# A change to a kernel

A Trainium2 kernel in Tile. Each change is traced through the code before it is run; then its result is given, and at the end why.

## The kernel

This version passes the check below. Lines that stand in the diff are not repeated here, as marked.

~~~python
# ... lines 1 to 4 stand in the diff
from concourse.bass import ds
from concourse.masks import make_identity
from concourse._compat import with_exitstack
F32 = mybir.dt.float32
I32 = mybir.dt.int32
AF = mybir.ActivationFunctionType
ALU = mybir.AluOpType
AX = mybir.AxisListType
PSUM = bass.MemoryType.PSUM
DRAM = bass.MemoryType.DRAM
P = 128
D = 128
GT = 8
GE = GT * P
W = 128
# ... lines 20 to 26 stand in the diff
    tc: tile.TileContext,
    n_edges: int,
    x: bass.AP,
# ... lines 30 to 35 stand in the diff
    we1: bass.AP,
    be1: bass.AP,
    we2: bass.AP,
    be2: bass.AP,
    wn1: bass.AP,
    bn1: bass.AP,
    wn2: bass.AP,
    bn2: bass.AP,
    out: bass.AP,
):
    nc = tc.nc
    N = x.shape[0]
    EF = ef_t.shape[0]
    NT = src_t.shape[1]
# ... lines 50 to 330 stand in the diff
    from concourse.bass_utils import run_bass_kernel_spmd
    a = {k: np.asarray(v) for k, v in inputs.items()}
    n_edges = a["src"].shape[0]
    pad = -n_edges % GE
    def by_tile(v, fill):
        return np.pad(v, (0, pad), constant_values=fill).reshape(-1, P).T
    arrays = {
        "x": a["x"],
# ... lines 339 to 344 stand in the diff
        "we1": a["L1_gnn_We1"],
        "be1": a["L1_gnn_be1"].reshape(-1, 1),
        "we2": a["L1_gnn_We2"],
        "be2": a["L1_gnn_be2"].reshape(1, -1),
        "wn1": a["L1_gnn_Wn1"],
        "bn1": a["L1_gnn_bn1"].reshape(-1, 1),
        "wn2": a["L1_gnn_Wn2"],
        "bn2": a["L1_gnn_bn2"].reshape(1, -1),
    }
    arrays = {f"in_{k}": np.ascontiguousarray(v) for k, v in arrays.items()}
    nc = bacc.Bacc("TRN2", target_bir_lowering=False, num_devices=1)
    args = [
        nc.dram_tensor(k, v.shape, mybir.dt.from_np(v.dtype), kind="ExternalInput").ap()
        for k, v in arrays.items()
    ]
    args.append(nc.dram_tensor("out_x", a["x"].shape, F32, kind="ExternalOutput").ap())
    with tile.TileContext(nc) as tc:
        kernel_body(tc, n_edges, *args)
    r = run_bass_kernel_spmd(nc, [arrays], core_ids=[0])
    return r.results[0]["out_x"]
~~~

## The check

Each version is built for the chip and then run in the instruction-level simulator with its race detector on. The run must end, and the outputs must be finite and agree with the reference within bounds. A version can fail by a data race, a semaphore race, a deadlock, NaN or inf, wrong values, a read of memory that it has not written, or a refusal by the build. The simulator fills memory that was never written with NaN and refuses most reads of bytes that still belong to an earlier tile. Tile gives a tile its slot at its first write; tiles of one tag take their slots in the order in which the code first writes them, while other ready work may be reordered; a deadlock over slots is found when the kernel is built.

## Change 1, to the kernel above

~~~diff
--- before.py
+++ after.py
@@ -1,4 +1,4 @@
-from contextlib import ExitStack, nullcontext
+from contextlib import ExitStack
 import concourse.bass as bass
 import concourse.tile as tile
 from concourse import mybir
@@ -20,7 +20,32 @@
 WG = 512
 GL = 4
 NB = 4
+HB = 6
+OB = 3
+EB = 2
+SLACK = 3 * GE // 2
 EPS = 1e-5
+def batches_of(n_nodes):
+    batches = []
+    n0 = 0
+    while n0 < n_nodes:
+        nt = min(NB, (n_nodes - n0) // P)
+        rows = P if nt else n_nodes - n0
+        nt = max(nt, 1)
+        batches.append((n0, rows, nt))
+        n0 += rows * nt
+    return batches
+def last_groups(n_nodes, n_edges):
+    ng = -(-n_edges // GE)
+    ends = [n0 + rows * nt for n0, rows, nt in batches_of(n_nodes)]
+    return [min(ng - 1, -(-(end * n_edges // n_nodes + SLACK) // GE)) for end in ends]
+def starts_needed(n_nodes, n_edges):
+    ng = -(-n_edges // GE)
+    need = [0] * ng
+    for (n0, rows, nt), e in zip(batches_of(n_nodes), last_groups(n_nodes, n_edges)):
+        for g in range(e + 1, ng):
+            need[g] = n0 + rows * nt
+    return need
 @with_exitstack
 def kernel_body(
     ctx: ExitStack,
@@ -30,6 +55,7 @@
     src_t: bass.AP,
     dst_t: bass.AP,
     ef_t: bass.AP,
+    need: bass.AP,
     w_rel_t: bass.AP,
     w_root_t: bass.AP,
     b_rel: bass.AP,
@@ -50,281 +76,556 @@
     NG = NT // GT
     NW = -(-N // WG)
     assert NG <= 512 and N + W <= NW * WG
-    batches = []
-    n0 = 0
-    while n0 < N:
-        nt = min(NB, (N - n0) // P)
-        rows = P if nt else N - n0
-        nt = max(nt, 1)
-        batches.append((n0, rows, nt))
-        n0 += rows * nt
-    const = ctx.enter_context(tc.tile_pool(name="const", bufs=1))
-    state = ctx.enter_context(tc.tile_pool(name="state", bufs=1))
-    dram = ctx.enter_context(tc.tile_pool(name="dram", bufs=1, space=DRAM))
-    h0_d = dram.tile([N, D], F32, name="h0_d")
-    h1_d = dram.tile([N, D], F32, name="h1_d")
-    agg = state.tile([P, NW * WG], F32, name="agg")
-    keep = state.tile([P, -(-N // P), D], F32, name="keep")
-    src_sb = const.tile([P, NT], I32, name="src_sb")
-    nc.sync.dma_start(out=src_sb, in_=src_t)
-    def load(ap, name):
-        t = const.tile(list(ap.shape), F32, name=name)
-        nc.scalar.dma_start(out=t, in_=ap)
-        return t
-    w_root_sb = load(w_root_t, "w_root_sb")
-    w_rel_sb = load(w_rel_t, "w_rel_sb")
-    we1_sb, we2_sb = load(we1, "we1_sb"), load(we2, "we2_sb")
-    wn1_sb, wn2_sb = load(wn1, "wn1_sb"), load(wn2, "wn2_sb")
-    be1_sb, bn1_sb = load(be1, "be1_sb"), load(bn1, "bn1_sb")
-    def load_rows(ap, name):
-        t = const.tile([P, D], F32, name=name)
-        nc.scalar.dma_start(out=t, in_=ap.to_broadcast([P, D]))
-        return t
-    b_rel_sb = load_rows(b_rel, "b_rel_sb")
-    be2_sb = load_rows(be2, "be2_sb")
-    bn2_sb = load_rows(bn2, "bn2_sb")
-    ident = const.tile([P, P], F32, name="ident")
-    make_identity(nc, ident)
-    eps = const.tile([P, 1], F32, name="eps")
-    nc.vector.memset(eps, EPS)
-    ones_c = const.tile([P, 1], F32, name="ones_c")
-    nc.vector.memset(ones_c, 1.0)
-    ones_r = const.tile([1, P], F32, name="ones_r")
-    nc.vector.memset(ones_r, 1.0)
-    iota = const.tile([P, WG], F32, name="iota")
-    nc.gpsimd.iota(
-        iota, pattern=[[1, WG]], base=0, channel_multiplier=0,
-        allow_small_or_imprecise_dtypes=True,
-    )
-    nc.vector.memset(agg, 0.0)
-    base_i = const.tile([1, NG], I32, name="base_i")
-    rel = const.tile([P, NG, GT], F32, name="rel")
-    rest = const.tile([P, NG, GT], F32, name="rest")
-    n_rest = const.tile([1, NG], I32, name="n_rest")
-    any_rest = const.tile([1, 1], I32, name="any_rest")
-    with (
-        tc.tile_pool(name="setup", bufs=1) as sp,
-        tc.tile_pool(name="setup_ps", bufs=1, space=PSUM) as pp,
-    ):
-        dst_i = sp.tile([P, NG, GT], I32, name="dst_i")
-        nc.sync.dma_start(out=dst_i, in_=dst_t.rearrange("p (g t) -> p g t", t=GT))
-        dst_f = sp.tile([P, NG, GT], F32, name="dst_f")
-        nc.vector.tensor_copy(dst_f, dst_i)
-        nc.vector.tensor_copy(base_i, dst_i[0:1, :, 0])
-        base_f = sp.tile([1, NG], F32, name="base_f")
-        nc.vector.tensor_copy(base_f, dst_i[0:1, :, 0])
-        base_ps = pp.tile([P, NG], F32, name="base_ps")
-        nc.tensor.matmul(base_ps, ones_r, base_f, start=True, stop=True)
-        base_b = sp.tile([P, NG], F32, name="base_b")
-        nc.vector.tensor_copy(base_b, base_ps)
-        nc.vector.tensor_sub(rel, dst_f, base_b.unsqueeze(2).to_broadcast([P, NG, GT]))
-        inside = sp.tile([P, NG, GT], F32, name="inside")
-        nc.vector.tensor_scalar(inside, rel, 0.0, None, op0=ALU.is_ge)
-        nc.vector.scalar_tensor_tensor(inside, rel, float(W), inside, op0=ALU.is_lt, op1=ALU.mult)
-        gone = sp.tile([P, NG, GT], F32, name="gone")
-        nc.vector.scalar_tensor_tensor(gone, dst_f, 1.0, inside, op0=ALU.add, op1=ALU.mult)
-        nc.vector.tensor_sub(rest, dst_f, gone)
-        left = sp.tile([P, NG, GT], F32, name="left")
-        nc.vector.tensor_scalar(left, rest, 0.0, None, op0=ALU.is_ge)
-        count = sp.tile([P, NG], F32, name="count")
-        nc.vector.tensor_reduce(count, left, AX.X, ALU.add)
-        count_ps = pp.tile([1, NG], F32, name="count_ps")
-        nc.tensor.matmul(count_ps, ones_c, count, start=True, stop=True)
-        nc.vector.tensor_copy(n_rest, count_ps)
-        total = sp.tile([1, 1], F32, name="total")
-        nc.vector.tensor_reduce(total, count_ps, AX.X, ALU.add)
-        nc.vector.tensor_copy(any_rest, total)
-    def norm_relu(pool, xt, rows, nt):
-        st = pool.tile([P, NB, 6], F32, name="st")
-        mv = pool.tile([P, NB, 2], F32, name="mv")
-        for t in range(nt):
-            nc.vector.bn_stats(st[:rows, t, :], xt[:rows, t, :])
-            nc.vector.bn_aggr(mv[:rows, t, :], st[:rows, t, :])
-        sd = pool.tile([P, NB], F32, name="sd")
-        nc.scalar.activation(sd[:rows, :nt], mv[:rows, :nt, 1], AF.Sqrt, bias=eps[:rows])
-        rs = pool.tile([P, NB], F32, name="rs")
-        nc.vector.reciprocal(rs[:rows, :nt], sd[:rows, :nt])
-        nm = pool.tile([P, NB], F32, name="nm")
-        nc.vector.scalar_tensor_tensor(
-            nm[:rows, :nt], mv[:rows, :nt, 0], -1.0, rs[:rows, :nt], op0=ALU.mult, op1=ALU.mult
-        )
-        h = pool.tile([P, NB, D], F32, name="h")
-        for t in range(nt):
-            nc.scalar.activation(
-                h[:rows, t, :], xt[:rows, t, :], AF.Relu,
-                bias=nm[:rows, t : t + 1], scale=rs[:rows, t : t + 1],
-            )
-        return h
+    batches = batches_of(N)
+    ready = last_groups(N, n_edges)
+    NBT = len(batches)
     def rows_of(ap, n0, rows, nt):
         return ap[n0 : n0 + rows * nt, :].rearrange("(t p) d -> p t d", p=rows)
     def all_rows(t, rows, nt):
         return t.unsqueeze(1).to_broadcast([P, NB, D])[:rows, :nt, :]
+    const = ctx.enter_context(tc.tile_pool(name="const", bufs=1))
+    dram = ctx.enter_context(tc.tile_pool(name="dram", bufs=1, space=DRAM))
+    def single(shape, name, dtype=F32):
+        return const.tile(shape, dtype, name=name)
+    h0_d = dram.tile([N, D], F32, name="h0_d")
+    h1_d = dram.tile([N, D], F32, name="h1_d")
+    agg = single([P, NW * WG], "agg")
+    keep = single([P, -(-N // P), D], "keep")
+    src_sb = single([P, NT], "src_sb", I32)
+    rel = single([P, NG, GT], "rel")
+    base_i = single([1, NG], "base_i", I32)
+    bad_i = single([1, 1], "bad_i", I32)
+    w_root_sb, w_rel_sb = single([D, D], "w_root_sb"), single([D, D], "w_rel_sb")
+    we1_sb, we2_sb = single([EF, D], "we1_sb"), single([D, D], "we2_sb")
+    wn1_sb, wn2_sb = single([D, D], "wn1_sb"), single([D, D], "wn2_sb")
+    be1_sb, bn1_sb = single([D, 1], "be1_sb"), single([D, 1], "bn1_sb")
+    be2_sb = single([P, D], "be2_sb")
+    b_rel_r, bn2_r = single([1, NB, D], "b_rel_r"), single([1, NB, D], "bn2_r")
+    ident, iota = single([P, P], "ident"), single([P, WG], "iota")
+    eps, ones_c, ones_r = single([P, 1], "eps"), single([P, 1], "ones_c"), single([1, P], "ones_r")
     with (
-        tc.tile_pool(name="n0", bufs=3) as np_,
-        tc.tile_pool(name="n0_ps", bufs=2, space=PSUM) as pp,
+        tc.tile_pool(name="fast", bufs=1) as fp,
+        tc.tile_pool(name="fast_ps", bufs=1, space=PSUM) as pp,
     ):
-        for n0, rows, nt in batches:
-            t0 = n0 // P
-            xt = np_.tile([P, NB, D], F32, name="xt")
-            nc.sync.dma_start(out=xt[:rows, :nt, :], in_=rows_of(x, n0, rows, nt))
-            h = norm_relu(np_, xt, rows, nt)
-            nc.scalar.dma_start(out=rows_of(h0_d, n0, rows, nt), in_=h[:rows, :nt, :])
-            tp = pp.tile([P, NB, P], F32, name="tp")
+        def many(n, shape, name, dtype=F32):
+            return [fp.tile(shape, dtype, name=f"{name}{i}") for i in range(n)]
+        dst_i, = many(1, [P, NG, GT], "dst_i", I32)
+        base_f, need_f, count = (many(1, [1, NG], n)[0] for n in ("base_f", "need_f", "count"))
+        inside_n, = many(1, [P, 1], "inside_n")
+        total, = many(1, [1, 2], "total")
+        hs = many(HB, [P, GT, D], "hs")
+        oh = many(OB, [P, GT, W], "oh")
+        ef = many(EB, [EF, GE], "ef")
+        hid = many(2, [P, NB * P], "hid")
+        st, mv = many(2, [P, NB, 6], "st"), many(2, [P, NB, 2], "mv")
+        sd, rs, nm = many(2, [P, NB], "sd"), many(2, [P, NB], "rs"), many(2, [P, NB], "nm")
+        stn, = many(1, [P, NB, 6], "stn")
+        mvn, = many(1, [P, NB, 2], "mvn")
+        sdn, rsn, nmn = (many(1, [P, NB], n)[0] for n in ("sdn", "rsn", "nmn"))
+        xt = many(3, [P, NB, D], "xt")
+        h0 = many(1, [P, NB, D], "h0")
+        hT = many(3, [P, NB, P], "hT")
+        h1 = many(2, [P, NB, D], "h1")
+        hid2 = many(1, [P, NB * P], "hid2")
+        ot = many(2, [P, NB, D], "ot")
+        io_b, ap0, ap1, b3, b4, b5, b6, b7 = (
+            pp.tile([P, WG], F32, name=f"bank{i}") for i in range(8)
+        )
+        io, ap = io_b[:, :W], [ap0[:, :W], ap1[:, :W]]
+        wp = [b.rearrange("p (t d) -> p t d", d=D) for b in (b3, b4)]
+        tp = b3.rearrange("p (t d) -> p t d", d=P)
+        op = b5.rearrange("p (t d) -> p t d", d=D)
+        hp = [b6, b7]
+        AB, WB = len(ap), len(wp)
+        V, A, T, G, S = nc.vector, nc.scalar, nc.tensor, nc.gpsimd, nc.sync
+        sems, counts, seen, done = {}, {}, {}, {}
+        def inc(ins, sem, by=1):
+            if sem not in sems:
+                sems[sem], counts[sem] = tc.alloc_semaphore(f"s_{sem}"), 0
+            ins.then_inc(sems[sem], by)
+            counts[sem] += by
+            return sem, counts[sem]
+        def at(engine, *needs):
+            best = {}
+            for need_ in needs:
+                if need_ is not None:
+                    best[need_[0]] = max(best.get(need_[0], 0), need_[1])
+            for sem, n in best.items():
+                if n > seen.get((engine.engine, sem), 0):
+                    seen[engine.engine, sem] = n
+                    engine.wait_ge(sems[sem], n)
+        halves = []
+        tiles_of, last = {}, {}
+        for g in range(NG):
+            for c in range(2):
+                n = max(0, min(NB, -(-(n_edges - g * GE) // P) - c * NB))
+                tiles_of[g, c] = n
+                if n:
+                    last[g] = c
+                    halves.append((g, c))
+        place = {k: i for i, k in enumerate(halves)}
+        def fetch(layer, g):
+            for t in range(GT):
+                c = t // NB
+                if t - c * NB >= tiles_of[g, c]:
+                    continue
+                if t == 0:
+                    k = layer * NG + g
+                    at(G, done["src", 0 if g < 8 else 1], done.get(("ap", k - HB)))
+                    if layer:
+                        at(G, *(done["h1 out", b] for b in range(max(0, NBT - 2), NBT)))
+                ins = G.indirect_dma_start(
+                    out=hs[(layer * NG + g) % HB][:, t, :], out_offset=None,
+                    in_=h1_d if layer else x,
+                    in_offset=bass.IndirectOffsetOnAxis(
+                        ap=src_sb[:, g * GT + t : g * GT + t + 1], axis=0
+                    ),
+                )
+                done["hs", layer, g, c] = inc(ins, f"hs{(layer * NG + g) % HB}_{c}", 16)
+        def rows_in(layer, g):
+            return hs[(layer * NG + g) % HB]
+        def compare(layer, g):
+            n = tiles_of[g, 0] + tiles_of[g, 1]
+            k = layer * NG + g
+            at(V, done.get(("ap", k - OB)), done["rel"])
+            ins = V.tensor_tensor(
+                oh[k % OB][:, :n, :],
+                io.unsqueeze(1).to_broadcast([P, n, W]),
+                rel[:, g, :n].unsqueeze(2).to_broadcast([P, n, W]),
+                ALU.is_equal,
+            )
+            done["oh", k] = inc(ins, "dve")
+        def stats(layer, xr, n, rows, st_, mv_, sd_, free):
+            at(V, *free)
+            for t in range(n):
+                ins = V.bn_stats(st_[:rows, t, :], xr[:rows, t, :])
+            at(V, inc(ins, "dve"))
+            for t in range(n):
+                ins = V.bn_aggr(mv_[:rows, t, :], st_[:rows, t, :])
+            at(A, inc(ins, "dve"))
+            ins = A.activation(sd_[:rows, :n], mv_[:rows, :n, 1], AF.Sqrt, bias=eps[:rows])
+            return inc(ins, "act")
+        def scales(n, rows, mv_, sd_, rs_, nm_, deviations):
+            at(V, deviations)
+            ins = V.reciprocal(rs_[:rows, :n], sd_[:rows, :n])
+            at(V, inc(ins, "dve"))
+            ins = V.scalar_tensor_tensor(
+                nm_[:rows, :n], mv_[:rows, :n, 0], -1.0, rs_[:rows, :n], op0=ALU.mult, op1=ALU.mult
+            )
+            return inc(ins, "dve")
+        def normalized(h, xr, n, rows, rs_, nm_):
+            for t in range(n):
+                ins = A.activation(
+                    h[:rows, t, :], xr[:rows, t, :], AF.Relu,
+                    bias=nm_[:rows, t : t + 1], scale=rs_[:rows, t : t + 1],
+                )
+            return inc(ins, "act")
+        def norm_a(i):
+            g, c = halves[i]
+            xr = rows_in(0, g)[:, c * NB : (c + 1) * NB, :]
+            b = i % 2
+            done["sd", i] = stats(
+                0, xr, tiles_of[g, c], P, st[b], mv[b], sd[b],
+                (done["hs", 0, g, c], done.get(("h", i - 2))),
+            )
+        def norm_b(i):
+            g, c = halves[i]
+            xr = rows_in(0, g)[:, c * NB : (c + 1) * NB, :]
+            b, n = i % 2, tiles_of[g, c]
+            at(A, scales(n, P, mv[b], sd[b], rs[b], nm[b], done["sd", i]))
+            done["h", i] = normalized(xr, xr, n, P, rs[b], nm[b])
+        def load(g):
+            n = (tiles_of[g, 0] + tiles_of[g, 1]) * P
+            if g >= EB:
+                at(S, done["hp", place[g - EB, last[g - EB]]])
+            ins = S.dma_start(out=ef[g % EB][:, :n], in_=ef_t[:, g * GE : g * GE + n])
+            done["ef", g] = inc(ins, f"ef{g % EB}", 16)
+        def hidden(i):
+            g, c = halves[i]
+            n = tiles_of[g, c] * P
+            at(T, done["ef", g], done.get(("hid", i - 2)), done["const"])
+            ins = T.matmul(
+                hp[i % 2][:, :n], we1_sb, ef[g % EB][:, c * NB * P : c * NB * P + n],
+                start=True, stop=True,
+            )
+            done["hp", i] = inc(ins, "pe")
+            at(A, done["hp", i], done.get(("wp", i - 2)))
+            ins = A.activation(hid[i % 2][:, :n], hp[i % 2][:, :n], AF.Silu, bias=be1_sb)
+            done["hid", i] = inc(ins, "act")
+            if c == last[g] and g + EB < NG:
+                load(g + EB)
+        def weigh(i):
+            g, c = halves[i]
+            n = tiles_of[g, c]
+            at(T, done["hid", i], done.get(("msg", i - WB)), done["hT free"])
+            for t in range(n):
+                ins = T.matmul(
+                    wp[i % WB][:, t, :], hid[i % 2][:, t * P : (t + 1) * P], we2_sb,
+                    start=True, stop=True,
+                )
+            done["wp", i] = inc(ins, "pe")
+            w = wp[i % WB][:, :n, :]
+            h = rows_in(1, g)[:, c * NB : c * NB + n, :]
+            at(V, done["wp", i])
+            ins = V.tensor_add(w, w, all_rows(be2_sb, P, n))
+            at(V, inc(ins, "dve"), done["hs", 1, g, c])
+            done["msg", i] = inc(V.tensor_mul(h, w, h), "dve")
+        def scatter(layer, i):
+            g, c = halves[i]
+            k = layer * NG + g
+            at(T, done["msg", i] if layer else done["h", i], done["oh", k], done.get(("add", k - AB)))
+            for t in range(tiles_of[g, c]):
+                ins = T.matmul(
+                    ap[k % AB], rows_in(layer, g)[:, c * NB + t, :], oh[k % OB][:, c * NB + t, :],
+                    start=(c == 0 and t == 0), stop=(c == last[g] and t == tiles_of[g, c] - 1),
+                )
+            if c == last[g]:
+                done["ap", k] = inc(ins, "pe")
+        firsts = {}
+        def add(layer, g):
+            k = layer * NG + g
+            if g % GL == 0:
+                _, firsts[k // 1] = nc.values_load_multi_w_load_instructions(
+                    base_i[0:1, g : min(g + GL, NG)],
+                    engines=[mybir.EngineType.DVE], min_val=0, max_val=N - 1,
+                )
+            at(V, done["ap", k], done.get(("add", k - 1)), done["agg"])
+            window = agg[:, ds(firsts[k - g % GL][g % GL], W)]
+            done["add", k] = inc(V.tensor_add(window, window, ap[k % AB]), "dve")
+        def node_load(b):
+            n0, rows, nt = batches[b]
+            at(S, done.get(("x1", b - 3)))
+            ins = S.dma_start(out=xt[b % 3][:rows, :nt, :], in_=rows_of(x, n0, rows, nt))
+            done["xt", b] = inc(ins, f"xt{b % 3}", 16)
+        def node_root(b):
+            n0, rows, nt = batches[b]
+            xr = xt[b % 3]
+            dev = stats(0, xr, nt, rows, stn, mvn, sdn, (done["xt", b], done.get("nodes act")))
+            at(A, scales(nt, rows, mvn, sdn, rsn, nmn, dev), done.get(("tp", b - 1)))
+            at(T, normalized(h0[0], xr, nt, rows, rsn, nmn), done.get(("hT", b - 1)), done["ident"])
             for t in range(nt):
-                nc.tensor.transpose(tp[:, t, :rows], h[:rows, t, :], ident[:rows, :rows])
-            hT = np_.tile([P, NB, P], F32, name="hT")
-            nc.scalar.copy(hT[:, :nt, :rows], tp[:, :nt, :rows])
-            rp = pp.tile([P, NB, D], F32, name="rp")
-            for t in range(nt):
-                nc.tensor.matmul(rp[:rows, t, :], hT[:, t, :rows], w_root_sb, start=True, stop=True)
-            nc.vector.tensor_add(
-                xt[:rows, :nt, :], xt[:rows, :nt, :], all_rows(b_rel_sb, rows, nt)
-            )
-            nc.vector.tensor_add(
-                keep[:rows, t0 : t0 + nt, :], rp[:rows, :nt, :], xt[:rows, :nt, :]
-            )
-    def gather(hs, h_d, idx, tiles):
-        for t in range(tiles):
-            nc.gpsimd.indirect_dma_start(
-                out=hs[:, t, :], out_offset=None, in_=h_d,
-                in_offset=bass.IndirectOffsetOnAxis(ap=idx[:, t : t + 1], axis=0),
-            )
-    def weigh(pool, pp, hs, ef, tiles):
-        msg = pool.tile([P, GT, D], F32, name="msg")
-        for c in range(0, tiles, NB):
-            n = min(NB, tiles - c)
-            hp = pp.tile([P, NB * P], F32, name="hp")
-            nc.tensor.matmul(
-                hp[:, : n * P], we1_sb, ef[:, c * P : (c + n) * P], start=True, stop=True
-            )
-            hid = pool.tile([P, NB * P], F32, name="hid")
-            nc.scalar.activation(hid[:, : n * P], hp[:, : n * P], AF.Silu, bias=be1_sb)
-            wp = pp.tile([P, NB, D], F32, name="wp")
-            for t in range(n):
-                nc.tensor.matmul(
-                    wp[:, t, :], hid[:, t * P : (t + 1) * P], we2_sb, start=True, stop=True
-                )
-            nc.vector.tensor_add(msg[:, c : c + n, :], wp[:, :n, :], all_rows(be2_sb, P, n))
-            nc.vector.tensor_mul(
-                msg[:, c : c + n, :], msg[:, c : c + n, :], hs[:, c : c + n, :]
-            )
-        return msg
-    def edges(h_d, weighted, tag):
-        with (
-            tc.tile_pool(name=f"e{tag}", bufs=3) as ep,
-            tc.tile_pool(name=f"e{tag}_ps", bufs=2, space=PSUM) as pp,
-        ):
-            added = {}
-            for g in range(NG):
-                if g % GL == 0:
-                    with tc.issue_after(added[g - GL]) if g else nullcontext():
-                        _, firsts = nc.values_load_multi_w_load_instructions(
-                            base_i[0:1, g : min(g + GL, NG)],
-                            engines=[mybir.EngineType.DVE], min_val=0, max_val=N - 1,
-                        )
-                tiles = min(GT, -(-(n_edges - g * GE) // P))
-                hs = ep.tile([P, GT, D], F32, name="hs", bufs=4)
-                gather(hs, h_d, src_sb[:, g * GT : (g + 1) * GT], tiles)
-                if weighted:
-                    ef = ep.tile([EF, GE], F32, name="ef")
-                    nc.sync.dma_start(
-                        out=ef[:, : tiles * P], in_=ef_t[:, g * GE : g * GE + tiles * P]
-                    )
-                oh = ep.tile([P, GT, W], F32, name="oh", bufs=2)
-                nc.vector.tensor_tensor(
-                    oh[:, :tiles, :],
-                    iota[:, :W].unsqueeze(1).to_broadcast([P, tiles, W]),
-                    rel[:, g, :tiles].unsqueeze(2).to_broadcast([P, tiles, W]),
-                    ALU.is_equal,
-                )
-                msg = weigh(ep, pp, hs, ef, tiles) if weighted else hs
-                ap = pp.tile([P, W], F32, name="ap")
-                for t in range(tiles):
-                    nc.tensor.matmul(
-                        ap, msg[:, t, :], oh[:, t, :], start=(t == 0), stop=(t == tiles - 1)
-                    )
-                window = agg[:, ds(firsts[g % GL], W)]
-                added[g] = nc.vector.tensor_add(window, window, ap).ins
-        with (
-            tc.tile_pool(name=f"r{tag}", bufs=1) as ep,
-            tc.tile_pool(name=f"r{tag}_ps", bufs=2, space=PSUM) as pp,
-        ):
-            some = nc.values_load(any_rest[0:1, 0:1], min_val=0, max_val=NT * P)
-            with tc.If(some > 0):
-                with tc.For_i(0, NG, 1) as g:
-                    n = nc.values_load(n_rest[0:1, ds(g, 1)], min_val=0, max_val=GE)
-                    with tc.If(n > 0):
-                        idx = ep.tile([P, GT], I32, name="idx")
-                        nc.sync.dma_start(out=idx, in_=src_t[:, ds(g * GT, GT)])
-                        far = ep.tile([P, GT], F32, name="far")
-                        nc.vector.tensor_copy(
-                            far, rest.rearrange("p g t -> p (g t)")[:, ds(g * GT, GT)]
-                        )
-                        hs = ep.tile([P, GT, D], F32, name="hs")
-                        gather(hs, h_d, idx, GT)
-                        msg = hs
-                        if weighted:
-                            ef = ep.tile([EF, GE], F32, name="ef")
-                            nc.sync.dma_start(out=ef, in_=ef_t[:, ds(g * GE, GE)])
-                            msg = weigh(ep, pp, hs, ef, GT)
-                        for w in range(NW):
-                            off = ep.tile([P, GT], F32, name="off", bufs=2)
-                            nc.vector.tensor_scalar_add(off, far, float(-w * WG))
-                            oh = ep.tile([P, GT, WG], F32, name="oh")
-                            nc.vector.tensor_tensor(
-                                oh,
-                                iota.unsqueeze(1).to_broadcast([P, GT, WG]),
-                                off.unsqueeze(2).to_broadcast([P, GT, WG]),
-                                ALU.is_equal,
-                            )
-                            ap = pp.tile([P, WG], F32, name="ap")
-                            for t in range(GT):
-                                nc.tensor.matmul(
-                                    ap, msg[:, t, :], oh[:, t, :],
-                                    start=(t == 0), stop=(t == GT - 1),
-                                )
-                            nc.vector.tensor_add(
-                                agg[:, w * WG : (w + 1) * WG], agg[:, w * WG : (w + 1) * WG], ap
-                            )
-    edges(h0_d, False, 0)
-    with (
-        tc.tile_pool(name="n1", bufs=3) as np_,
-        tc.tile_pool(name="n1_ps", bufs=2, space=PSUM) as pp,
-    ):
-        for n0, rows, nt in batches:
-            t0 = n0 // P
-            op = pp.tile([P, NB, D], F32, name="op")
+                ins = T.transpose(tp[:, t, :rows], h0[0][:rows, t, :], ident[:rows, :rows])
+            done["tp", b] = inc(ins, "pe")
+            at(A, done["tp", b], done.get(("op", b - 3)))
+            done["hT", b] = inc(A.copy(hT[b % 3][:, :nt, :rows], tp[:, :nt, :rows]), "act")
+            done["nodes act"] = done["hT", b]
+        def node_sum(b):
+            n0, rows, nt = batches[b]
+            at(T, done["hT", b], done["add", ready[b]], done.get(("keep", b - 1)), done["const"], done["ones"])
+            T.matmul(
+                op[:rows, :nt, :], ones_r[:, :rows], b_rel_r[:, :nt, :], start=True, stop=False
+            )
             for t in range(nt):
                 s = n0 + t * rows
-                nc.tensor.matmul(op[:rows, t, :], agg[:, s : s + rows], w_rel_sb, start=True, stop=True)
-            kt = keep[:rows, t0 : t0 + nt, :]
-            nc.vector.tensor_add(kt, op[:rows, :nt, :], kt)
-            h = norm_relu(np_, keep[:, t0 : t0 + nt, :], rows, nt)
-            nc.sync.dma_start(out=rows_of(h1_d, n0, rows, nt), in_=h[:rows, :nt, :])
-            nc.vector.tensor_add(kt, kt, h[:rows, :nt, :])
-            nc.vector.tensor_add(kt, kt, all_rows(bn2_sb, rows, nt))
-            nc.vector.memset(agg[:, n0 : n0 + rows * nt], 0.0)
-    edges(h1_d, True, 1)
+                T.matmul(op[:rows, t, :], agg[:, s : s + rows], w_rel_sb, start=False, stop=False)
+                ins = T.matmul(
+                    op[:rows, t, :], hT[b % 3][:, t, :rows], w_root_sb, start=False, stop=(t == nt - 1)
+                )
+            done["op", b] = inc(ins, "pe")
+            at(V, done["op", b])
+            o = op[:rows, :nt, :]
+            ins = V.tensor_add(o, o, xt[b % 3][:rows, :nt, :])
+            done["x1", b] = inc(ins, "dve")
+            done["dev", b] = stats(
+                0, op, nt, rows, stn, mvn, sdn, (done["x1", b], done.get("nodes act"))
+            )
+            ins = V.memset(agg[:, n0 : n0 + rows * nt], 0.0)
+            done["agg"] = inc(ins, "dve")
+        def node_norm(b):
+            n0, rows, nt = batches[b]
+            at(A, scales(nt, rows, mvn, sdn, rsn, nmn, done["dev", b]), done.get(("h1 out", b - 2)),
+               done.get(("keep", b - 2)))
+            done["h1", b] = normalized(h1[b % 2], op, nt, rows, rsn, nmn)
+            done["nodes act"] = done["h1", b]
+            at(S, done["h1", b])
+            ins = S.dma_start(out=rows_of(h1_d, n0, rows, nt), in_=h1[b % 2][:rows, :nt, :])
+            done["h1 out", b] = inc(ins, f"h1out{b % 2}", 16)
+        def node_keep(b):
+            n0, rows, nt = batches[b]
+            t0 = n0 // P
+            at(V, done["h1", b])
+            ins = V.tensor_add(keep[:rows, t0 : t0 + nt, :], op[:rows, :nt, :], h1[b % 2][:rows, :nt, :])
+            done["keep", b] = inc(ins, "dve")
+        def node_hidden(b):
+            n0, rows, nt = batches[b]
+            m = rows * nt
+            at(T, done["add", NG + ready[b]], done.get(("ot", b - 1)), done["keep", NBT - 1])
+            ins = T.matmul(b5[:, :m], wn1_sb, agg[:, n0 : n0 + m], start=True, stop=True)
+            at(A, inc(ins, "pe"), done.get(("out mm", b - 1)))
+            ins = A.activation(hid2[0][:, :m], b5[:, :m], AF.Silu, bias=bn1_sb)
+            done["hid2", b] = inc(ins, "act")
+        def node_out(b):
+            n0, rows, nt = batches[b]
+            t0 = n0 // P
+            at(T, done["hid2", b])
+            T.matmul(op[:rows, :nt, :], ones_r[:, :rows], bn2_r[:, :nt, :], start=True, stop=False)
+            for t in range(nt):
+                ins = T.matmul(
+                    op[:rows, t, :], hid2[0][:, t * rows : (t + 1) * rows], wn2_sb,
+                    start=False, stop=(t == nt - 1),
+                )
+            done["out mm", b] = inc(ins, "pe")
+            at(V, done["out mm", b], done.get(("out", b - 2)))
+            o = ot[b % 2][:rows, :nt, :]
+            ins = V.tensor_add(o, op[:rows, :nt, :], keep[:rows, t0 : t0 + nt, :])
+            done["ot", b] = inc(ins, "dve")
+            at(S, done["ot", b])
+            done["out", b] = inc(S.dma_start(out=rows_of(out, n0, rows, nt), in_=o), f"out{b % 2}", 16)
+        with tc.tile_critical():
+            first = min(8, NG) * GT
+            done["src", 0] = inc(S.dma_start(out=src_sb[:, :first], in_=src_t[:, :first]), "src0", 16)
+            ins = S.dma_start(out=dst_i, in_=dst_t.rearrange("p (g t) -> p g t", t=GT))
+            done["dst"] = inc(ins, "dst", 16)
+            if first < NT:
+                ins = S.dma_start(out=src_sb[:, first:], in_=src_t[:, first:])
+            done["src", 1] = inc(ins, "src1", 16) if first < NT else done["src", 0]
+            done["need"] = inc(S.dma_start(out=need_f, in_=need), "need", 16)
+            for t, ap_ in (
+                (w_root_sb, w_root_t), (w_rel_sb, w_rel_t), (we1_sb, we1), (we2_sb, we2),
+                (wn1_sb, wn1), (wn2_sb, wn2), (be1_sb, be1), (bn1_sb, bn1),
+                (be2_sb, be2.to_broadcast([P, D])),
+                (b_rel_r, b_rel.unsqueeze(1).to_broadcast([1, NB, D])),
+                (bn2_r, bn2.unsqueeze(1).to_broadcast([1, NB, D])),
+            ):
+                done["const"] = inc(A.dma_start(out=t, in_=ap_), "const", 16)
+            ins = G.iota(
+                iota, pattern=[[1, WG]], base=0, channel_multiplier=0,
+                allow_small_or_imprecise_dtypes=True,
+            )
+            done["iota"] = inc(ins, "pool")
+            at(G, inc(G.memset(ident, 0.0), "pool"))
+            ins = G.affine_select(
+                out=ident, in_=ident, compare_op=ALU.not_equal, fill=1.0, base=0,
+                pattern=[[-1, P]], channel_multiplier=1,
+            )
+            done["ident"] = inc(ins, "pool")
+            V.memset(eps, EPS)
+            V.memset(ones_c, 1.0)
+            done["ones"] = inc(V.memset(ones_r, 1.0), "dve")
+            at(A, done["ones"])
+            at(V, done["iota"])
+            V.tensor_copy(io, iota[:, :W])
+            at(V, done["dst"])
+            V.tensor_copy(base_i, dst_i[0:1, :, 0])
+            ins = V.tensor_copy(base_f, dst_i[0:1, :, 0])
+            at(T, inc(ins, "dve"), done["ones"])
+            ins = T.matmul(b4[:, :NG], ones_r, base_f, start=True, stop=True)
+            base_ps = inc(ins, "pe")
+            at(V, base_ps)
+            ins = V.tensor_sub(rel, dst_i, b4[:, :NG].unsqueeze(2).to_broadcast([P, NG, GT]))
+            done["rel"] = inc(ins, "dve")
+            done["agg"] = inc(V.memset(agg, 0.0), "dve")
+            def check_a():
+                room = keep.rearrange("p t d -> p (t d)")[:, : NT].rearrange("p (g t) -> p g t", t=GT)
+                at(V, done["rel"], done["need"])
+                ins = V.tensor_scalar(room, rel, 0.0, None, op0=ALU.is_ge)
+                at(V, inc(ins, "dve"))
+                ins = V.scalar_tensor_tensor(room, rel, float(W), room, op0=ALU.is_lt, op1=ALU.mult)
+                at(V, inc(ins, "dve"))
+                V.tensor_reduce(inside_n, room, AX.XY, ALU.add)
+                ins = V.tensor_tensor(count, base_f, need_f, ALU.is_lt)
+                at(V, inc(ins, "dve"))
+                ins = V.tensor_reduce(total[:, 1:2], count, AX.X, ALU.add)
+                at(T, inc(ins, "dve"))
+                ins = T.matmul(b4[0:1, :1], ones_c, inside_n, start=True, stop=True)
+                done["inside"] = inc(ins, "pe")
+            def check_b():
+                at(V, done["inside"])
+                ins = V.tensor_scalar(total[:, 0:1], b4[0:1, :1], -1.0, float(n_edges), op0=ALU.mult, op1=ALU.add)
+                at(V, inc(ins, "dve"))
+                ins = V.tensor_add(total[:, 0:1], total[:, 0:1], total[:, 1:2])
+                at(V, inc(ins, "dve"))
+                done["hT free"] = inc(V.tensor_copy(bad_i, total[:, 0:1]), "dve")
+            beside = {0: {}, 1: {}}
+            def plan(layer, i, what):
+                beside[layer].setdefault(min(max(i, 0), len(halves)), []).append(what)
+            plan(0, 4, check_a)
+            plan(0, 6, check_b)
+            before = len(halves)
+            roots = []
+            for b in reversed(range(NBT)):
+                before = min(2 * ready[b] - 4, before - 4)
+                roots.append((b, before))
+            for b, i in reversed(roots):
+                plan(0, i - 6, lambda b=b: node_load(b))
+                plan(0, i, lambda b=b: node_root(b))
+            for b in range(NBT):
+                i = place.get((ready[b] + 1, 0), len(halves)) + 1
+                plan(0, i, lambda b=b: node_sum(b))
+                plan(0, i + 1, lambda b=b: node_norm(b))
+                plan(0, i + 2, lambda b=b: node_keep(b))
+                plan(1, i, lambda b=b: node_hidden(b))
+                plan(1, i + 1, lambda b=b: node_out(b))
+            for layer in range(2):
+                k = layer * NG
+                for g in range(min(HB, NG)):
+                    fetch(layer, g)
+                for g in range(min(OB - 1, NG)):
+                    compare(layer, g)
+                if layer:
+                    for i in range(min(3, len(halves))):
+                        hidden(i)
+                        if i < 2:
+                            weigh(i)
+                for i, (g, c) in enumerate(halves):
+                    if not layer:
+                        norm_a(i)
+                    if c == 0 and g + OB - 1 < NG:
+                        compare(layer, g + OB - 1)
+                    if c == (0 if not layer else last[g]) and g:
+                        add(layer, g - 1)
+                    if not layer:
+                        norm_b(i)
+                    elif i + 3 < len(halves):
+                        hidden(i + 3)
+                    scatter(layer, i)
+                    if layer and i + 2 < len(halves):
+                        weigh(i + 2)
+                    if c == last[g] and g + HB < NG:
+                        fetch(layer, g + HB)
+                    for what in beside[layer].get(i, ()):
+                        what()
+                    if not layer and i == len(halves) - 8:
+                        for g_ in range(min(EB, NG)):
+                            load(g_)
+                add(layer, NG - 1)
+                for what in beside[layer].get(len(halves), ()):
+                    what()
+            for b in range(max(0, NBT - 2), NBT):
+                at(S, done["out", b])
     with (
-        tc.tile_pool(name="n2", bufs=3) as np_,
-        tc.tile_pool(name="n2_ps", bufs=2, space=PSUM) as pp,
+        tc.tile_pool(name="slow", bufs=1) as sp,
+        tc.tile_pool(name="slow_ps", bufs=1, space=PSUM) as pp,
     ):
-        for n0, rows, nt in batches:
-            t0, m = n0 // P, rows * nt
-            hp = pp.tile([P, NB * P], F32, name="hp")
-            nc.tensor.matmul(hp[:, :m], wn1_sb, agg[:, n0 : n0 + m], start=True, stop=True)
-            hid = np_.tile([P, NB * P], F32, name="hid")
-            nc.scalar.activation(hid[:, :m], hp[:, :m], AF.Silu, bias=bn1_sb)
-            op = pp.tile([P, NB, D], F32, name="op")
+        def norm_relu(xt, rows, nt):
+            st = sp.tile([P, NB, 6], F32, name="st")
+            mv = sp.tile([P, NB, 2], F32, name="mv")
             for t in range(nt):
+                nc.vector.bn_stats(st[:rows, t, :], xt[:rows, t, :])
+                nc.vector.bn_aggr(mv[:rows, t, :], st[:rows, t, :])
+            sd = sp.tile([P, NB], F32, name="sd")
+            nc.scalar.activation(sd[:rows, :nt], mv[:rows, :nt, 1], AF.Sqrt, bias=eps[:rows])
+            rs = sp.tile([P, NB], F32, name="rs")
+            nc.vector.reciprocal(rs[:rows, :nt], sd[:rows, :nt])
+            nm = sp.tile([P, NB], F32, name="nm")
+            nc.vector.scalar_tensor_tensor(
+                nm[:rows, :nt], mv[:rows, :nt, 0], -1.0, rs[:rows, :nt], op0=ALU.mult, op1=ALU.mult
+            )
+            h = sp.tile([P, NB, D], F32, name="h")
+            for t in range(nt):
+                nc.scalar.activation(
+                    h[:rows, t, :], xt[:rows, t, :], AF.Relu,
+                    bias=nm[:rows, t : t + 1], scale=rs[:rows, t : t + 1],
+                )
+            return h
+        def all_edges(h_d, weighted):
+            nc.vector.memset(agg, 0.0)
+            with tc.For_i(0, NG, 1) as g:
+                idx = sp.tile([P, GT], I32, name="idx")
+                nc.sync.dma_start(out=idx, in_=src_t[:, ds(g * GT, GT)])
+                to_i = sp.tile([P, GT], I32, name="to_i")
+                nc.sync.dma_start(out=to_i, in_=dst_t[:, ds(g * GT, GT)])
+                to = sp.tile([P, GT], F32, name="to")
+                nc.vector.tensor_copy(to, to_i)
+                hs = sp.tile([P, GT, D], F32, name="hs")
+                for t in range(GT):
+                    nc.gpsimd.indirect_dma_start(
+                        out=hs[:, t, :], out_offset=None, in_=h_d,
+                        in_offset=bass.IndirectOffsetOnAxis(ap=idx[:, t : t + 1], axis=0),
+                    )
+                if weighted:
+                    ef = sp.tile([EF, GE], F32, name="ef")
+                    nc.sync.dma_start(out=ef, in_=ef_t[:, ds(g * GE, GE)])
+                    for c in range(0, GT, NB):
+                        hp = pp.tile([P, NB * P], F32, name="hp")
+                        nc.tensor.matmul(
+                            hp, we1_sb, ef[:, c * P : (c + NB) * P], start=True, stop=True
+                        )
+                        hid = sp.tile([P, NB * P], F32, name="hid")
+                        nc.scalar.activation(hid, hp, AF.Silu, bias=be1_sb)
+                        wp = pp.tile([P, NB, D], F32, name="wp")
+                        for t in range(NB):
+                            nc.tensor.matmul(
+                                wp[:, t, :], hid[:, t * P : (t + 1) * P], we2_sb,
+                                start=True, stop=True,
+                            )
+                        msg = sp.tile([P, NB, D], F32, name="msg")
+                        nc.vector.tensor_add(msg, wp, all_rows(be2_sb, P, NB))
+                        nc.vector.tensor_mul(hs[:, c : c + NB, :], msg, hs[:, c : c + NB, :])
+                for w in range(NW):
+                    off = sp.tile([P, GT], F32, name="off")
+                    nc.vector.tensor_scalar_add(off, to, float(-w * WG))
+                    oh = sp.tile([P, GT, WG], F32, name="oh")
+                    nc.vector.tensor_tensor(
+                        oh,
+                        iota.unsqueeze(1).to_broadcast([P, GT, WG]),
+                        off.unsqueeze(2).to_broadcast([P, GT, WG]),
+                        ALU.is_equal,
+                    )
+                    ap = pp.tile([P, WG], F32, name="ap")
+                    for t in range(GT):
+                        nc.tensor.matmul(
+                            ap, hs[:, t, :], oh[:, t, :], start=(t == 0), stop=(t == GT - 1)
+                        )
+                    part = agg[:, w * WG : (w + 1) * WG]
+                    nc.vector.tensor_add(part, part, ap)
+        bad = nc.values_load(bad_i[0:1, 0:1], min_val=0, max_val=NT * P + NG)
+        with tc.If(bad > 0):
+            for n0, rows, nt in batches:
+                xt = sp.tile([P, NB, D], F32, name="xt")
+                nc.sync.dma_start(out=xt[:rows, :nt, :], in_=rows_of(x, n0, rows, nt))
+                h = norm_relu(xt, rows, nt)
+                nc.sync.dma_start(out=rows_of(h0_d, n0, rows, nt), in_=h[:rows, :nt, :])
+                tp = pp.tile([P, NB, P], F32, name="tp")
+                for t in range(nt):
+                    nc.tensor.transpose(tp[:, t, :rows], h[:rows, t, :], ident[:rows, :rows])
+                hT = sp.tile([P, NB, P], F32, name="hT")
+                nc.scalar.copy(hT[:, :nt, :rows], tp[:, :nt, :rows])
+                rp = pp.tile([P, NB, D], F32, name="rp")
                 nc.tensor.matmul(
-                    op[:rows, t, :], hid[:, t * rows : (t + 1) * rows], wn2_sb, start=True, stop=True
-                )
-            ot = np_.tile([P, NB, D], F32, name="ot")
-            nc.vector.tensor_add(
-                ot[:rows, :nt, :], op[:rows, :nt, :], keep[:rows, t0 : t0 + nt, :]
-            )
-            nc.sync.dma_start(out=rows_of(out, n0, rows, nt), in_=ot[:rows, :nt, :])
+                    rp[:rows, :nt, :], ones_r[:, :rows], b_rel_r[:, :nt, :], start=True, stop=False
+                )
+                for t in range(nt):
+                    nc.tensor.matmul(
+                        rp[:rows, t, :], hT[:, t, :rows], w_root_sb, start=False, stop=(t == nt - 1)
+                    )
+                nc.vector.tensor_add(
+                    keep[:rows, n0 // P : n0 // P + nt, :], rp[:rows, :nt, :], xt[:rows, :nt, :]
+                )
+            all_edges(h0_d, False)
+            for n0, rows, nt in batches:
+                op = pp.tile([P, NB, D], F32, name="op")
+                for t in range(nt):
+                    s = n0 + t * rows
+                    nc.tensor.matmul(
+                        op[:rows, t, :], agg[:, s : s + rows], w_rel_sb, start=True, stop=True
+                    )
+                kt = keep[:rows, n0 // P : n0 // P + nt, :]
+                nc.vector.tensor_add(kt, op[:rows, :nt, :], kt)
+                h = norm_relu(keep[:, n0 // P : n0 // P + nt, :], rows, nt)
+                nc.sync.dma_start(out=rows_of(h1_d, n0, rows, nt), in_=h[:rows, :nt, :])
+                nc.vector.tensor_add(kt, kt, h[:rows, :nt, :])
+            all_edges(h1_d, True)
+            for n0, rows, nt in batches:
+                m = rows * nt
+                hp = pp.tile([P, NB * P], F32, name="hp")
+                nc.tensor.matmul(hp[:, :m], wn1_sb, agg[:, n0 : n0 + m], start=True, stop=True)
+                hid = sp.tile([P, NB * P], F32, name="hid")
+                nc.scalar.activation(hid[:, :m], hp[:, :m], AF.Silu, bias=bn1_sb)
+                op = pp.tile([P, NB, D], F32, name="op")
+                nc.tensor.matmul(
+                    op[:rows, :nt, :], ones_r[:, :rows], bn2_r[:, :nt, :], start=True, stop=False
+                )
+                for t in range(nt):
+                    nc.tensor.matmul(
+                        op[:rows, t, :], hid[:, t * rows : (t + 1) * rows], wn2_sb,
+                        start=False, stop=(t == nt - 1),
+                    )
+                ot = sp.tile([P, NB, D], F32, name="ot")
+                nc.vector.tensor_add(
+                    ot[:rows, :nt, :], op[:rows, :nt, :], keep[:rows, n0 // P : n0 // P + nt, :]
+                )
+                nc.sync.dma_start(out=rows_of(out, n0, rows, nt), in_=ot[:rows, :nt, :])
 def kernel(**inputs):
     import numpy as np
     import concourse.bacc as bacc
@@ -339,6 +640,7 @@
         "src_t": by_tile(a["src"], 0),
         "dst_t": by_tile(a["dst"], -1),
         "ef_t": np.pad(a["edge_attr_50"].T, ((0, 0), (0, pad))),
+        "need": np.array([starts_needed(a["x"].shape[0], n_edges)], np.float32),
         "w_rel_t": a["L0_gnn_W_rel"].T,
         "w_root_t": a["L0_gnn_W_root"].T,
         "b_rel": a["L0_gnn_b_rel"].reshape(1, -1),
~~~

### Trace

1. Hunks in order.
- Import: `nullcontext` goes, along with `issue_after`, its only printed user.
- Constants and helpers: `HB`, `OB`, `EB`, `SLACK`, `batches_of`, `last_groups`, `starts_needed`.
- Signature: `need` after `ef_t`.
- Body: one `tile_critical` with hand-made semaphores (`dve`, `act`, `pe`, `pool`, and DMA ones per slot); six `hs`, three `oh`, two `ef`, three `xt` and three `hT` buffers; eight one-bank PSUM tiles; then a `slow` path under `tc.If(bad > 0)`.
- Host: array `need`, placed after `ef_t`, which matches the signature.

2. Can the critical section deadlock? `at` waits only on values that `inc` has already returned, so each wait names an instruction traced earlier. Every engine runs in trace order, hence no cycle. The real dangers are a `done[...]` not yet set (an exception) and a `done.get` returning None where a wait was needed.

3. Semaphore sharing. `hs{slot}_{c}` gets up to four DMAs, but the only wait is on the sum. The slot's next gather waits `done.get(("ap", k - HB))`; `ap` follows `scatter`, which follows `h` or `msg`, which follows the `hs` wait. `const` gets 11 × 16 = 176 and is waited only at 176. `ef`, `xt`, `h1out` and `out` each reissue after a consumer that waited. `src0`, `src1`, `dst` and `need` are single-use. About 30 semaphores in all, against the 256 on the core, of which some are reserved.

4. Layer 0, halves by hand. i=0: `norm_a(0)` waits its gather and writes `st[0]`, `mv[0]`; Scalar writes `sd[0]`. `compare(0, 2)` has no `ap` of -1 to wait for, and `oh[2]` is fresh. `norm_b` waits `sd`, and A normalizes in place. i=2 (g=1, c=0): `norm_a` waits `h` 0; `compare` of 3 waits `ap` 0; `add(0,0)` waits `ap` 0; `scatter` of group 1 uses `ap1`. i=4: `scatter` of group 2 reuses `ap0` and waits `add` 0, traced at i=2. Same-engine reads such as `bn_aggr` after `bn_stats` have `at(V, inc(ins, "dve"))` between them. Closed.

5. Layer 1. The preamble gives `hidden(0)`, `weigh(0)`, `hidden(1)`, `weigh(1)`, `hidden(2)`; `hidden(2)` writes `hid[0]` and needs `wp` 0, present. Iteration i traces `hidden(i+3)`, needing `wp` i+1, traced at i-1; then `weigh(i+2)`, needing `msg` i. `hidden(4)` needs `ef` 2, loaded inside `hidden(1)`; that load waits `hp` of group 0's last half. Closed.

6. Bank b3 is both `tp` and `wp[0]`. Does `weigh(0)` wait for the last `hT` copy out of b3, since `hT free` is set early in `check_b`? The T wait on `done["hid", 0]` is an `act` value later than every `hT` copy on the same strict-FIFO engine. Bank b4: `hT free` follows the read in `check_b`. Closed.

7. Bank b5 (`op`). The bias matmul covers `nt*128` columns with `start=True`; all others use `start=False`, so only one clear per batch. The Trainium skill's PSUM page says a clear takes the whole bank, so one clear is right. V adds and takes statistics; A reads after `scales`; V reads again after `h1`; T's next `node_sum` waits `keep`. In layer 1, `node_hidden` waits `keep` of the last batch and `ot` b-1. No two engines overlap there.

8. Plan positions. For a full group, `node_sum` sits at 2·ready+3, `norm` at 2·ready+4, `keep` at 2·ready+5. `add(ready)` is traced at 2·ready+2, so `done["add", ready[b]]` exists. If `ready` grows by at least one group per batch, `sum(b)` lands at or after `keep(b-1)`, and lists keep batch order. Clipped entries at `len(halves)` also stay in batch order.

9. `stn`, `mvn`, `sdn` have one copy. Could `node_root` fall between `node_sum` and `node_norm`? Roots sit at even indices and are planned before norms, so a root at 2·ready+4 would overwrite `mvn` and `sdn` before `scales`. An unshifted root is at 2·ready'-4, so this needs ready'-ready = 4, about 4096 edges per 512 nodes, degree near 8. Likewise `node_load(b)` needs `sum(b-3)` traced: 2·ready[b]-10 > 2·ready[b-3]+3, so a gap of 7.

10. Node and edge counts are not printed. A window of 128 nodes for 1024 edges suits a mean degree above 8. At 16 a batch takes 8 groups: roots and norms stay apart, and the three-batch gap is 24. At the end with N a multiple of 512, ready is NG-1 after NG-6: the last root at 2NG-6, the previous norm at 2NG-8 and keep at 2NG-7. No collision. For a ragged end, N=10000 and E=160000 as a trial: roots 300, 304, 308; norm 296 and keep 297 before them; last load at 302 after sum at 295. It holds, though it is a dependence on size, not on a guard.

11. `agg`. Sum of batch b reads columns below its end, after `add[ready]`. Later windows start at a base of at least `need[g]`, or `bad_i` becomes positive and the slow path recomputes all. The memset follows V's wait on `op`. Layer-1 adds wait `done["agg"]`. Columns past N stay zero, because the one-hot there is zero.

12. First reads and operands. `eps` is covered by A's wait on `ones`. `base_i` is loaded to registers after V waited `rel`. `be2_sb` reaches V through `wp`, behind T's `const` wait. Partial tails use `n`, `rows`, `nt`. `room` borrows `keep` before any `node_keep`. `h1_d` is complete before layer-1 gathers by waits on the last two `h1 out`, which chain by parity. Vector ops take one PSUM input each; GpSimd touches only SBUF.

13. Space. Fast PSUM is eight banks; slow tags are `tp`, `rp`, `hp`, `op`, `wp`, `ap`, six banks after release. Fast SBUF is roughly 72 KiB plus the N- and NT-sized tiles; the old edge pool alone held about 54 KiB, so growth is moderate and the total cannot be formed.

14. Weighing. All waits traced close. The riskiest access is the overwrite of `mvn` and `xt` through plan positions; at the likely degree it closes by `before = min(2 * ready[b] - 4, before - 4)`. The remaining doubt is the unseen sizes, where a race would come first. A pass is the forecast.

Verdict before the run: it passes the check (chance of passing: 72 in 100).

### Result

The version passed the check.

## Why change 1 passed

A near version failed with a semaphore race:

~~~text
SemaphoreRace: Activation (I-19455) waits for semaphore $122 s_h1out >= 368, which can be met by SP (I-18834) (incremented it to 368) and also by SP (I-19433) (incremented it to 384): on hardware the wait may pass after either.
~~~

From that version to this one:

~~~diff
--- before.py
+++ after.py
@@ -174,5 +174,5 @@
                     at(G, done["src", 0 if g < 8 else 1], done.get(("ap", k - HB)))
                     if layer:
-                        at(G, done["h1"])
+                        at(G, *(done["h1 out", b] for b in range(max(0, NBT - 2), NBT)))
                 ins = G.indirect_dma_start(
                     out=hs[(layer * NG + g) % HB][:, t, :], out_offset=None,
@@ -340,5 +340,5 @@
             at(S, done["h1", b])
             ins = S.dma_start(out=rows_of(h1_d, n0, rows, nt), in_=h1[b % 2][:rows, :nt, :])
-            done["h1"] = done["h1 out", b] = inc(ins, "h1out", 16)
+            done["h1 out", b] = inc(ins, f"h1out{b % 2}", 16)
         def node_keep(b):
             n0, rows, nt = batches[b]
~~~

The easiest place to break is the `h1` store. `node_norm(b)` reuses `h1[b % 2]` and waits `done.get(("h1 out", b - 2))` while the store of b-1 may still be in flight. In the near version all stores increment one `h1out`. The b-th brings it to 16·(b+1), so 368 belongs to b=22 and 384 to b=23. The Activation wait for 368 is then likely that of `node_norm(24)`, and the message says either store may meet it.

The Trainium skill's DMA page gives the reason: stores on one queue do not complete in order, each counts as 16 partial increments, and it advises one semaphore per in-flight slot. The message gives the checker's verdict.

Here `inc(ins, f"h1out{b % 2}", 16)` separates the two. Store 22 takes `h1out0` to 192 and store 23 counts on `h1out1`. The next increment of `h1out0` is store 24, which SP issues only after `at(S, done["h1", b])`, hence after Activation has passed its wait.

With two counters the layer-1 gather needs both finals: `at(G, *(done["h1 out", b] for b in range(max(0, NBT - 2), NBT)))` names one store of each parity, and each total includes every earlier store of that parity. The other multi-buffered streams (`ef`, `xt`, `out`, `hs`) also carry the slot in the semaphore name.

On a chip. No chip run of this version is shown, and a pass in the simulator leaves that open.

The trace in hindsight. Step 3 decided it: `h1out` is reissued only after a consumer waited; step 12 adds that the last two stores "chain by parity". Step 3 gave this in one sentence without the `node_norm` wait behind it. Step 7's "all others use `start=False`, so only one clear per batch" is too wide for bank b5: in layer 1 `node_hidden` also writes it with `start=True`, harmlessly, because it waits `ot` of b-1 and `node_out` waits `hid2`. The recounts agree: 30 semaphores, 176 on `const`, 72 KiB, and positions 300, 304, 308 in the trial. Step 10 rested on guessed sizes; a wait for the 23rd store implies at least 25 batches, against 21 in its trial. The pass settles, for the tested size, the `mvn` and `xt` placement in the simulator, and the space left open in step 13. Other sizes: not run.

To carry over. When a change replaces generated waits by hand-made DMA semaphores over rotating buffers, check for each waited count that every later increment of that semaphore is ordered after the wait or after the increments that the wait counted. After splitting a semaphore by slot, check that whoever needs all transfers waits on the final count of every slot.
